# Rework of engine scheduling in the edge passes (pass A index staging, pass B one-hot building and window sums) and of the load step in the gate-and-norm phase

A Trainium2 kernel in raw Bass, reviewed for correctness before it was run.

## The reference

~~~python
import numpy as np
import jax
import jax.numpy as jnp
def _softmax(x, axis=-1):
    return jax.nn.softmax(x, axis=axis)
def _gelu(x):
    return jax.nn.gelu(x, approximate=True)
def _silu(x):
    return jax.nn.silu(x)
def _sigmoid(x):
    return jax.nn.sigmoid(x)
def _layernorm(x, axis=-1, eps=1e-05):
    m = jnp.mean(x, axis=axis, keepdims=True)
    v = jnp.var(x, axis=axis, keepdims=True)
    return (x - m) / jnp.sqrt(v + eps)
def _scatter_add(tgt, idx, src, axis=0):
    return tgt.at[idx].add(src)
def _segment_sum(src, seg, n):
    return jax.ops.segment_sum(src, seg, n)
kernel_name = 'mk_gnn_preln_d2_gnn_r8_50e8cd'
def setup_inputs(seed: int=0):
    np.random.seed(seed)
    _w = jnp.asarray
    def _rec_inputs():
        import jax
        import jax.numpy as jnp
        _gk = jax.random.key(seed)
        x = -0.000202 + 1 * jax.random.normal(jax.random.fold_in(_gk, 1), (12500, 128), jnp.float32)
        _s = jax.random.randint(jax.random.fold_in(_gk, 2), (100000,), 0, 12500, jnp.int32)
        _d = jax.random.randint(jax.random.fold_in(_gk, 3), (100000,), 0, 12500, jnp.int32)
        _loop = jnp.arange(12500, dtype=jnp.int32)
        src = jnp.concatenate([_s, _d, _loop])
        dst = jnp.concatenate([_d, _s, _loop])
        _o = jnp.argsort(dst, stable=True)
        src = src[_o]
        dst = dst[_o]
        edge_attr_128 = -8.16379e-05 + 0.999858 * jax.random.normal(jax.random.fold_in(_gk, 12), (212500, 128), jnp.float32)
        return (x, src, dst, edge_attr_128)
    x, src, dst, edge_attr_128 = _rec_inputs()
    def _L0_gnn_setup():
        import jax, jax.numpy as jnp
        import numpy as np
        N, IN, H, D = (6250, 128, 4, 32)
        HID = H * D
        E = 100000
        key = jax.random.key(seed)
        ks = jax.random.split(key, 16)
        s_in = 1.0 / np.sqrt(IN)
        s_g = 1.0 / np.sqrt(3 * HID)
        inp = {'feat': jax.random.normal(ks[0], (N, IN), jnp.float32), 'src': jax.random.randint(ks[1], (E,), 0, N, jnp.int32), 'dst': jax.random.randint(ks[2], (E,), 0, N, jnp.int32), 'Wq': jax.random.normal(ks[3], (IN, HID), jnp.float32) * s_in, 'bq': jnp.zeros((HID,), jnp.float32), 'Wk': jax.random.normal(ks[4], (IN, HID), jnp.float32) * s_in, 'bk': jnp.zeros((HID,), jnp.float32), 'Wv': jax.random.normal(ks[5], (IN, HID), jnp.float32) * s_in, 'bv': jnp.zeros((HID,), jnp.float32), 'Ws': jax.random.normal(ks[6], (IN, HID), jnp.float32) * s_in, 'bs': jnp.zeros((HID,), jnp.float32), 'Wg': jax.random.normal(ks[7], (3 * HID, 1), jnp.float32) * s_g, 'bg': jnp.zeros((1,), jnp.float32), 'gamma': jnp.ones((HID,), jnp.float32), 'beta': jnp.zeros((HID,), jnp.float32), 'alpha': jnp.asarray(0.25, jnp.float32)}
        return inp
    _L0_gnn_all = _L0_gnn_setup()
    _L0_gnn_in = {k: v for k, v in _L0_gnn_all.items() if k in ('Wq', 'bq', 'Wk', 'bk', 'Wv', 'bv', 'Ws', 'bs', 'Wg', 'bg', 'gamma', 'beta', 'alpha')}
    del _L0_gnn_all
    def _L1_gnn_setup():
        import jax, jax.numpy as jnp
        import numpy as np
        N_NODES = 6250
        N_EDGES = 100000
        D_IN = 128
        OUT = 128
        H = 4
        D = OUT // H
        NEG_SLOPE = 0.2
        def _leaky_relu(x):
            return jnp.where(x >= 0, x, NEG_SLOPE * x)
        def _edge_softmax(e, dst, n_nodes):
            m = jax.ops.segment_max(e, dst, num_segments=n_nodes)
            m = jnp.where(jnp.isfinite(m), m, 0.0)
            ex = jnp.exp(e - m[dst])
            s = jax.ops.segment_sum(ex, dst, num_segments=n_nodes)
            return ex / s[dst]
        key = jax.random.key(seed)
        ks = jax.random.split(key, 10)
        return {'X': jax.random.normal(ks[0], (N_NODES, D_IN), dtype=jnp.float32), 'X_edge': jax.random.normal(ks[1], (N_EDGES, D_IN), dtype=jnp.float32), 'W_src': jax.random.normal(ks[2], (OUT, D_IN), dtype=jnp.float32) * 0.05, 'W_dst': jax.random.normal(ks[3], (OUT, D_IN), dtype=jnp.float32) * 0.05, 'W_edge': jax.random.normal(ks[4], (OUT, D_IN), dtype=jnp.float32) * 0.05, 'attn_src': jax.random.normal(ks[5], (H, D), dtype=jnp.float32), 'attn_dst': jax.random.normal(ks[6], (H, D), dtype=jnp.float32), 'attn_edge': jax.random.normal(ks[7], (H, D), dtype=jnp.float32), 'src': jax.random.randint(ks[8], (N_EDGES,), 0, N_NODES, dtype=jnp.int32), 'dst': jax.random.randint(ks[9], (N_EDGES,), 0, N_NODES, dtype=jnp.int32)}
    _L1_gnn_all = _L1_gnn_setup()
    _L1_gnn_in = {k: v for k, v in _L1_gnn_all.items() if k in ('W_src', 'W_dst', 'W_edge', 'attn_src', 'attn_dst', 'attn_edge')}
    del _L1_gnn_all
    return {'x': x, 'src': src, 'dst': dst, 'edge_attr_128': edge_attr_128, 'L0_gnn_Wq': _L0_gnn_in['Wq'], 'L0_gnn_bq': _L0_gnn_in['bq'], 'L0_gnn_Wk': _L0_gnn_in['Wk'], 'L0_gnn_bk': _L0_gnn_in['bk'], 'L0_gnn_Wv': _L0_gnn_in['Wv'], 'L0_gnn_bv': _L0_gnn_in['bv'], 'L0_gnn_Ws': _L0_gnn_in['Ws'], 'L0_gnn_bs': _L0_gnn_in['bs'], 'L0_gnn_Wg': _L0_gnn_in['Wg'], 'L0_gnn_bg': _L0_gnn_in['bg'], 'L0_gnn_gamma': _L0_gnn_in['gamma'], 'L0_gnn_beta': _L0_gnn_in['beta'], 'L0_gnn_alpha': _L0_gnn_in['alpha'], 'L1_gnn_W_src': _L1_gnn_in['W_src'], 'L1_gnn_W_dst': _L1_gnn_in['W_dst'], 'L1_gnn_W_edge': _L1_gnn_in['W_edge'], 'L1_gnn_attn_src': _L1_gnn_in['attn_src'], 'L1_gnn_attn_dst': _L1_gnn_in['attn_dst'], 'L1_gnn_attn_edge': _L1_gnn_in['attn_edge']}
def reference(x, src, dst, edge_attr_128, L0_gnn_Wq, L0_gnn_bq, L0_gnn_Wk, L0_gnn_bk, L0_gnn_Wv, L0_gnn_bv, L0_gnn_Ws, L0_gnn_bs, L0_gnn_Wg, L0_gnn_bg, L0_gnn_gamma, L0_gnn_beta, L0_gnn_alpha, L1_gnn_W_src, L1_gnn_W_dst, L1_gnn_W_edge, L1_gnn_attn_src, L1_gnn_attn_dst, L1_gnn_attn_edge):
    import jax
    import jax.numpy as jnp
    def _L0_gnn_ref(feat, src, dst, Wq, bq, Wk, bk, Wv, bv, Ws, bs, Wg, bg, gamma, beta, alpha):
        import jax, jax.numpy as jnp
        import numpy as np
        N, IN, H, D = (6250, 128, 4, 32)
        HID = H * D
        E = 100000
        n = feat.shape[0]
        q = (feat @ Wq + bq).reshape(n, H, D)
        k = (feat @ Wk + bk).reshape(n, H, D)
        v = (feat @ Wv + bv).reshape(n, H, D)
        a = jnp.einsum('ehd,ehd->eh', q[src], k[dst]) / jnp.sqrt(jnp.float32(D))
        m = jax.ops.segment_max(a, dst, num_segments=n)
        m = jax.lax.stop_gradient(jnp.where(jnp.isfinite(m), m, 0.0))
        ex = jnp.exp(a - m[dst])
        denom = jax.ops.segment_sum(ex, dst, num_segments=n)
        denom = jnp.where(denom > 0, denom, 1.0)
        sa = ex / denom[dst]
        msg = v[src] * sa[:, :, None]
        agg = jax.ops.segment_sum(msg, dst, num_segments=n).reshape(n, HID)
        skip = feat @ Ws + bs
        g = jax.nn.sigmoid(jnp.concatenate([skip, agg, skip - agg], axis=-1) @ Wg + bg)
        rst = g * skip + (1.0 - g) * agg
        mu = rst.mean(-1, keepdims=True)
        var = rst.var(-1, keepdims=True)
        rst = (rst - mu) * jax.lax.rsqrt(var + 1e-05) * gamma + beta
        rst = jnp.where(rst >= 0, rst, alpha * rst)
        return rst
    def _L1_gnn_ref(X, X_edge, W_src, W_dst, W_edge, attn_src, attn_dst, attn_edge, src, dst):
        import jax, jax.numpy as jnp
        import numpy as np
        N_NODES = 6250
        N_EDGES = 100000
        D_IN = 128
        OUT = 128
        H = 4
        D = OUT // H
        NEG_SLOPE = 0.2
        def _leaky_relu(x):
            return jnp.where(x >= 0, x, NEG_SLOPE * x)
        def _edge_softmax(e, dst, n_nodes):
            m = jax.ops.segment_max(e, dst, num_segments=n_nodes)
            m = jnp.where(jnp.isfinite(m), m, 0.0)
            ex = jnp.exp(e - m[dst])
            s = jax.ops.segment_sum(ex, dst, num_segments=n_nodes)
            return ex / s[dst]
        n = X.shape[0]
        h_src = (X @ W_src.T).reshape(n, H, D)
        h_dst = (X @ W_dst.T).reshape(n, H, D)
        e_src = jnp.einsum('nhd,hd->nh', h_src, attn_src)
        e_dst = jnp.einsum('nhd,hd->nh', h_dst, attn_dst)
        e = _leaky_relu(e_src[src] + e_dst[dst])
        a = _edge_softmax(e, dst, n)
        m = a[:, :, None] * h_src[src]
        h_neigh = jax.ops.segment_sum(m, dst, num_segments=n)
        h_edge = (X_edge @ W_edge.T).reshape(-1, H, D)
        e_edge = jnp.einsum('ehd,hd->eh', h_edge, attn_edge)
        e2 = _leaky_relu(e_edge + e_dst[dst])
        a2 = _edge_softmax(e2, dst, n)
        h_edge_agg = jax.ops.segment_sum(a2[:, :, None] * h_edge, dst, num_segments=n)
        h = h_dst + h_neigh + h_edge_agg
        return h.reshape(n, H * D)
    h = jnp.maximum(_layernorm(x, axis=-1), 0.0)
    x = x + _L0_gnn_ref(h, src, dst, L0_gnn_Wq, L0_gnn_bq, L0_gnn_Wk, L0_gnn_bk, L0_gnn_Wv, L0_gnn_bv, L0_gnn_Ws, L0_gnn_bs, L0_gnn_Wg, L0_gnn_bg, L0_gnn_gamma, L0_gnn_beta, L0_gnn_alpha)
    h = jnp.maximum(_layernorm(x, axis=-1), 0.0)
    x = x + _L1_gnn_ref(h, edge_attr_128, L1_gnn_W_src, L1_gnn_W_dst, L1_gnn_W_edge, L1_gnn_attn_src, L1_gnn_attn_dst, L1_gnn_attn_edge, src, dst)
    return x
_drawn_inputs = setup_inputs
def setup_inputs(seed=0):
    import zlib
    import numpy as np
    out = dict(_drawn_inputs(seed))
    spreads = {'L0_gnn_bq': (0.0, 0.8),
     'L0_gnn_bk': (0.0, 0.759),
     'L0_gnn_bv': (0.0, 0.1),
     'L0_gnn_bs': (0.0, 0.1),
     'L0_gnn_gamma': (1.0, 0.2),
     'L0_gnn_beta': (0.0, 0.1)}
    factors = {}
    for name, (base, spread) in spreads.items():
        noise = np.random.default_rng([zlib.crc32(name.encode()), seed]).standard_normal(out[name].shape)
        drawn = base * np.exp(spread * noise) if base else spread * noise
        out[name] = jnp.asarray(drawn.astype(out[name].dtype))
    for name, factor in factors.items():
        out[name] = (out[name] * factor).astype(out[name].dtype)
    return out
~~~

## The kernel before

This version passed the check below.

Parts that the change does not touch are left out, as marked.

~~~python
from contextlib import ExitStack
import numpy as np
import concourse.bass as bass
from concourse import mybir
from concourse.alu_op_type import AluOpType as ALU
ACT = mybir.ActivationFunctionType
AX = mybir.AxisListType.X
F32 = mybir.dt.float32
I32 = mybir.dt.int32
P = 128
D = 128
H = 4
HD = D // H
GT = 4
CT = P // H
EPS = 1e-5
SLOPE = 0.2
BIG = 1e30
def sizes(n_nodes, n_edges):
    node_tiles = -(-(n_nodes + P + 1) // P)
    node_tiles += node_tiles % 2
    unit = P * P
    return node_tiles, -(-n_edges // unit) * P
def build(nc, A, n_nodes, n_edges):
    NT, ET = sizes(n_nodes, n_edges)
    NP = NT * P
    EP = ET * P
    G = ET // GT
    C = ET // CT
    ST = ET // P
    SL = ST * P
    assert G % 4 == 0 and G >= 12 and ET * H == C * P and C % GT == 0 and NP <= 2 * ET * H and 7 * SL <= NP
    def dram(name, shape):
        return nc.dram_tensor(name, shape, F32, kind="Internal").ap()
# ... lines 35 to 42 left out
    with ExitStack() as ctx:
        def sb(name, shape, dt=F32):
            return ctx.enter_context(nc.sbuf_tensor(name, shape, dt))
        phase_sems = []
        def sem(name):
            phase_sems.append(nc.alloc_semaphore(name=name))
# ... lines 49 to 56 left out
        X = sb("X", [P, NT, D])
        SUM = sb("SUM", [P, NP])
        W = sb("W", [P, 2 * ET * H])
        W1, W2 = W[:, 0:ET * H], W[:, ET * H:2 * ET * H]
        REL = sb("REL", [P, ET])
        SRC = sb("SRC", [P, ET], I32)
        SCR = sb("SCR", [P, 9472])
        ident = sb("ident", [P, P])
        iota_row = sb("iota_row", [P, P])
        psum = [ctx.enter_context(nc.psum_tensor(f"bank{i}", [P, 512], F32)) for i in range(8)]
# ... lines 67 to 73 left out
        def chained(eng, s):
# ... lines 75 to 79 left out
            return link
        def wait(eng, s, value):
            if not isinstance(value, int) or value > 0:
                eng.wait_ge(s, value)
        def done(eng, s, i, k, each=1):
            n = len(s)
            wait(eng, s[k % n], (i * (4 // n) + k // n + 1) * each)
        def loop(eng, n, body):
            body(0)
            if n > 1:
                with eng.Fori(1, n) as i:
                    body(i)
        def loop_ahead(eng, n, body):
            body(0, False)
            with eng.Fori(1, n - 1) as i:
                body(i, False)
            body(n - 1, True)
        def window_starts(eng, engine, first, i):
            return nc.values_load_multi_w_load_instructions(first[0:1, bass.ds(i * 4 * GT, 4 * GT)], engines=[engine],
                                                            min_val=0, max_val=n_nodes)[1]
        def cols(t, start, n):
            return t[:, bass.ds(start, n)]
        def setup():
# ... lines 103 to 107 left out
            with nc.Block() as block:
                @block.sync
                def _(sp):
                    sp.dma_start(SRC[:, :], A["src_tiles"]).then_inc(s_load, 16)
                    sp.dma_start(dst_i, A["dst_tiles"]).then_inc(s_load, 16)
                    sp.dma_start(first_i, A["tile_first"].partition_broadcast(P)).then_inc(s_load, 16)
                    for c in range(2):
                        ts = slice(c * NT // 2, (c + 1) * NT // 2)
                        sp.dma_start(X[:, ts, :], A["x"].rearrange("(t p) d -> p t d", p=P)[:, ts, :]).then_inc(s_load, 16)
                    sp.wait_ge(s_load, 5 * 16)
                @block.gpsimd
                def _(pool):
# ... lines 120 to 125 left out
                def _(dve):
                    link = chained(dve, s_chain)
                    dve.wait_ge(s_iota, 1)
                    link(nc.vector.tensor_copy(iota_row[:, :], iota_i))
                    dve.wait_ge(s_load, 5 * 16)
                    link(nc.vector.tensor_tensor(REL[:, :], dst_i, first_i, ALU.subtract))
        def moments(link, st, mean, dev, var, s_var):
# ... lines 133 to 140 left out
        def norm_stats(name, stats, scale_out, shift_out, tmp):
            s_stats, s_chain, s_var, s_std = (sem(f"{name}_{x}") for x in ("stats", "chain", "var", "std"))
            st = stats.rearrange("p (t k) -> p t k", k=6)
            with nc.Block() as block:
# ... lines 145 to 159 left out
                @block.scalar
                def _(act):
                    act.wait_ge(s_var, 1)
                    var = tmp[:, 2 * NT:3 * NT]
                    nc.scalar.activation(var, var, ACT.Sqrt).then_inc(s_std, 1)
        def node_tables(layer):
# ... lines 166 to 189 left out
            with nc.Block() as block:
                @block.sync
                def _(sp):
                    for to, of in loads:
                        sp.dma_start(to, of).then_inc(s_w, 16)
                    def step_sp(i):
                        for s in range(2):
                            wait(sp, s_out[s], i + 1)
                            for to, of in stores(bass.ds((i * 2 + s) * P, P), out[s]):
                                sp.dma_start(to, of).then_inc(s_stored[s], 16)
# ... lines 200 to 202 left out
                @block.scalar
                def _(act):
                    def step_act(i):
                        for s in range(2):
                            t = i * 2 + s
                            wait(act, s_T[s], i)
                            nc.scalar.activation(h[s], X[:, bass.ds(t, 1), :].rearrange("p a d -> p (a d)"),
                                                 ACT.Relu, bias=cols(shift, t, 1), scale=cols(scale, t, 1)).then_inc(s_h[s], 1)
                        for s in range(2):
                            wait(act, s_T[s], i + 1)
                            wait(act, s_mm[s], i)
                            nc.scalar.copy(hT[s], psum[s][:, 0:D]).then_inc(s_hT[s], 1)
                    loop(act, NT // 2, step_act)
                @block.tensor
                def _(pe):
                    pe.wait_ge(s_w, len(loads) * 16)
                    def step_pe(i):
                        for s in range(2):
                            wait(pe, s_h[s], i + 1)
                            wait(pe, s_hT[s], i)
                            nc.tensor.transpose(psum[s][:, 0:D], h[s], ident[:, :]).then_inc(s_T[s], 1)
                        for s in range(2):
                            wait(pe, s_hT[s], i + 1)
                            wait(pe, s_free[s], i)
                            nc.tensor.matmul(psum[2 + s][:, 0:width], hT[s], weights, start=True, stop=True).then_inc(s_mm[s], 1)
                    loop(pe, NT // 2, step_pe)
                @block.vector
                def _(dve):
                    dve.wait_ge(s_w, len(loads) * 16)
                    def step_dve(i):
                        for s in range(2):
                            bank, o = psum[2 + s], out[s]
                            wait(dve, s_mm[s], i + 1)
                            wait(dve, s_stored[s], i * each)
                            if layer == 0:
                                nc.vector.tensor_tensor(o, bank[:, :], extra, ALU.add).then_inc(s_out[s], 1)
                                wait(dve, s_out[s], i + 1)
                                dve.sem_inc(s_free[s], 1)
                            else:
                                at = X[:, bass.ds(i * 2 + s, 1), :].rearrange("p a d -> p (a d)")
                                nc.vector.tensor_copy(o[:, 0:D], bank[:, 0:D])
                                nc.vector.tensor_tensor(at, at, bank[:, D:2 * D], ALU.add)
                                wait(dve, s_out[1 - s], i + s)
                                nc.vector.tensor_tensor(prod, bank[:, 0:2 * D], extra, ALU.mult).then_inc(s_free[s], 1)
                                wait(dve, s_free[s], i + 1)
                                nc.vector.tensor_reduce(o[:, D:D + 2 * H], prod.rearrange("p (a d) -> p a d", d=HD), AX, ALU.add).then_inc(s_out[s], 1)
                    loop(dve, NT // 2, step_dve)
        def pass_a(layer):
# ... lines 251 to 258 left out
            window = [carve(GT * win) for _ in range(4)]
            onehot, onehotT = ([carve(GT * P) for _ in range(2)] for _ in range(2))
            work = [carve(GT * D if layer == 0 else 2 * GT * H) for _ in range(2)]
            index = [carve(GT).bitcast(I32) for _ in range(4)]
            xe = [carve(GT * P) for _ in range(4)] if layer == 1 else None
            if layer == 1:
                w_edge, blockdiag, w4 = carve(D), carve(H), carve(H)
            turn = carve(2)[0:1, :]
            first = SUM[0:1, 0:ET].bitcast(I32)
            s_first, s_prep, s_w4, s_zero, s_turn = (sem(f"{name}_{x}") for x in ("first", "prep", "w4", "zero", "turn"))
            s_index, s_got, s_kept, s_used = (sems(f"{name}_{x}", 4) for x in ("index", "got", "kept", "used"))
            s_win, s_side = (sems(f"{name}_{x}", 4) for x in ("window", "side"))
            s_hot, s_T, s_hotT, s_log = (sems(f"{name}_{x}", 2) for x in ("onehot", "T", "onehotT", "logits"))
            s_xe = sems(f"{name}_xedge", 4) if layer == 1 else None
            with nc.Block() as block:
                @block.sync
                def _(sp):
                    sp.dma_start(first, A["tile_first"]).then_inc(s_first, 16)
                    if layer == 1:
                        sp.dma_start(w_edge, A["W_edge"]).then_inc(s_prep, 16)
                        sp.wait_ge(s_zero, 1)
                        for h in range(H):
                            sp.dma_start(blockdiag[h * HD:(h + 1) * HD, h:h + 1],
                                         A["attn_edge"][h:h + 1, :].rearrange("a d -> d a")).then_inc(s_prep, 16)
                    sp.wait_ge(s_first, 16)
                    def step_sp(i):
                        starts = window_starts(sp, mybir.EngineType.SP, first, i)
                        for k in range(4):
                            g = i * 4 + k
                            done(sp, s_side, i, k - 4)
                            for j in range(GT):
                                sp.dma_start(window[k][:, j * win:(j + 1) * win], wtable[bass.ds(starts[k * GT + j], P), :]).then_inc(s_win[k], 16)
                            if layer == 1:
                                sp.dma_start(xe[k], A["xe_T"][:, bass.ds(g * GT * P, GT * P)]).then_inc(s_xe[k], 16)
                    loop(sp, G // 4, step_sp)
                @block.scalar
                def _(act):
                    def step_act(i):
                        for k in range(4):
                            done(act, s_got, i, k - 4, 16 * GT)
                            nc.scalar.copy(index[k], cols(SRC, (i * 4 + k) * GT, GT)).then_inc(s_index[k], 1)
                        for k in range(4):
                            done(act, s_T, i, k)
                            done(act, s_side, i, k - 2)
                            nc.scalar.copy(onehotT[k % 2], psum[k % 2][:, :]).then_inc(s_hotT[k % 2], 1)
                            done(act, s_got, i, k, 16 * GT)
                            kept = got[k].rearrange("p (t d) -> p t d", t=GT)[:, :, feat:feat + D]
                            to = gathered[bass.ds(i * 4 + k, 1), :, :].rearrange("a p (t d) -> (a p) t d", t=GT)
                            act.dma_start(to, kept).then_inc(s_kept[k], 16)
                    loop(act, G // 4, step_act)
                    for k in range(4):
                        act.wait_ge(s_kept[k], G // 4 * 16)
                @block.gpsimd
                def _(pool):
                    nc.gpsimd.memset(turn[:, 0:1], 0.0).then_inc(s_turn, 1)
                    pool.wait_ge(s_turn, 1)
                    def step_pool(i):
                        for k in range(4):
                            wait(pool, s_turn, i * 4 + k + 1)
                            done(pool, s_index, i, k)
                            done(pool, s_used, i, k - 4)
                            done(pool, s_kept, i, k - 4, 16)
                            nc.gpsimd.tensor_tensor(turn[:, 1:2], turn[:, 0:1], turn[:, 0:1], ALU.add).then_inc(s_turn, 1)
                            for j in range(GT):
                                pool.indirect_dma_start(out=got[k][:, j * row:(j + 1) * row], out_offset=None, in_=table,
                                                        in_offset=bass.IndirectOffsetOnAxis(ap=index[k][:, j:j + 1], axis=0)).then_inc(s_got[k], 16)
                    loop(pool, G // 4, step_pool)
                @block.tensor
                def _(pe):
                    if layer == 1:
                        pe.wait_ge(s_prep, 5 * 16)
                        nc.tensor.matmul(psum[4][:, 0:H], w_edge, blockdiag, start=True, stop=True).then_inc(s_w4, 1)
                        pe.wait_ge(s_w4, 2)
                    def transposes(i, k):
                        done(pe, s_hot, i, k)
                        done(pe, s_hotT, i, k - 2)
                        for j in range(GT):
                            last = nc.tensor.transpose(psum[k % 2][:, j * P:(j + 1) * P], onehot[k % 2][:, j * P:(j + 1) * P], ident[:, :])
                        last.then_inc(s_T[k % 2], 1)
                    def side(i, k):
                        done(pe, s_hotT, i, k)
                        done(pe, s_win, i, k, 16 * GT)
                        done(pe, s_used, i, k - 2)
                        bank, s = psum[2 + k % 2], k % 2
                        if layer == 1:
                            done(pe, s_xe, i, k, 16)
                        for j in range(GT):
# ... lines 346 to 348 left out
                            else:
# ... lines 350 to 353 left out
                                last = nc.tensor.matmul(o, xe[k][:, j * P:(j + 1) * P], w4, start=False, stop=True)
                        last.then_inc(s_side[k], 1)
                    transposes(0, 0)
                    def step_pe(i, last):
                        for k in range(4):
                            if not (last and k == 3):
# ... lines 360 to 363 left out
                def _(dve):
                    if layer == 1:
                        nc.vector.memset(blockdiag, 0.0).then_inc(s_zero, 1)
                        dve.wait_ge(s_w4, 1)
                        nc.vector.tensor_copy(w4, psum[4][:, 0:H]).then_inc(s_w4, 1)
                    def one_hots(i, k):
                        done(dve, s_T, i, k - 2)
                        rel = cols(REL, (i * 4 + k) * GT, GT).unsqueeze(2).broadcast_to([P, GT, P])
                        nc.vector.tensor_tensor(onehot[k % 2].rearrange("p (t n) -> p t n", t=GT), rel,
                                                iota_row[:, :].unsqueeze(1).broadcast_to([P, GT, P]), ALU.is_equal).then_inc(s_hot[k % 2], 1)
                    def logits(i, k):
                        done(dve, s_side, i, k)
# ... lines 376 to 379 left out
                        if layer == 0:
                            nc.vector.tensor_tensor(w.rearrange("p (t d) -> p t d", t=GT), rows[:, :, 0:D],
                                                    bank[:, :].rearrange("p (t d) -> p t d", t=GT), ALU.mult).then_inc(s_used[k], 1)
                            done(dve, s_used, i, k)
                            nc.vector.tensor_reduce(cols(W1, at, GT * H), w.rearrange("p (a d) -> p a d", d=HD), AX, ALU.add).then_inc(s_log[k % 2], 1)
                        else:
                            w1, w2 = w[:, 0:GT * H], w[:, GT * H:2 * GT * H]
# ... lines 387 to 390 left out
                            nc.vector.scalar_tensor_tensor(cols(W1, at, GT * H), w1, SLOPE, w1, ALU.mult, ALU.max)
                            nc.vector.scalar_tensor_tensor(cols(W2, at, GT * H), w2, SLOPE, w2, ALU.mult, ALU.max).then_inc(s_log[k % 2], 1)
                    one_hots(0, 0)
                    def step_dve(i, last):
                        for k in range(4):
                            if not (last and k == 3):
# ... lines 397 to 399 left out
        def transpose_all(name, src, dst):
            stage = SCR[:, SCR.shape[1] - GT * P:]
            s_stage, s_T, s_copied = (sem(f"{name}_{x}") for x in ("stage", "T", "copied"))
            with nc.Block() as block:
                @block.scalar
                def _(act):
                    def step_act(i):
                        wait(act, s_T, i)
                        nc.scalar.copy(stage, cols(src, i * GT * P, GT * P)).then_inc(s_stage, 1)
                    loop(act, C // GT, step_act)
                @block.tensor
                def _(pe):
                    def step_pe(i):
                        wait(pe, s_stage, i + 1)
                        wait(pe, s_copied, i)
                        for j in range(GT):
                            last = nc.tensor.transpose(psum[0][:, j * P:(j + 1) * P], stage[:, j * P:(j + 1) * P], ident[:, :])
                        last.then_inc(s_T, 1)
                    loop(pe, C // GT, step_pe)
                @block.vector
                def _(dve):
                    def step_dve(i):
                        wait(dve, s_T, i + 1)
                        nc.vector.tensor_copy(cols(dst, i * GT * P, GT * P), psum[0][:, :]).then_inc(s_copied, 1)
                    loop(dve, C // GT, step_dve)
        def edge_softmax(name, W, scale):
            carve = Carve()
            keep_prev, keep_next, head_part, tail_part, cost = (carve(SL) for _ in range(5))
# ... lines 428 to 440 left out
            with nc.Block() as block:
# ... lines 442 to 457 left out
                def _(dve):
# ... lines 459 to 477 left out
                    def carries(per_strip, none, op0, op1):
# ... lines 479 to 484 left out
                        v.tensor_tensor_scan(strip_b[0:1, 0:P][:, ::-1], per_strip[0:1, P:2 * P][:, ::-1],
                                             psum[0][0:1, P:2 * P][:, ::-1], none, op0, op1).then_inc(s_strips, 1)
                        dve.wait_ge(s_Tstrips, turns[0] - 1)
                        link(v.tensor_copy(carry, psum[1][:, 0:2]))
# ... lines 489 to 512 left out
                @block.scalar
                def _(act):
                    for h in range(H):
                        act.wait_ge(s_sub, h + 1)
                        nc.scalar.activation(heads[:, h, :], heads[:, h, :], ACT.Exp, scale=scale).then_inc(s_exp, 1)
                @block.tensor
                def _(pe):
                    for n in range(1 + 2 * H):
                        ends = (flags[:, 0:1], flags[:, 1:2]) if n == 0 else (fwd[:, SL - 1:SL], bwd[:, 0:1])
                        pe.wait_ge(s_ends, n + 1)
                        nc.tensor.transpose(psum[0][0:1, 0:P], ends[0], ident[:, :])
                        nc.tensor.transpose(psum[0][0:1, P:2 * P], ends[1], ident[:, :]).then_inc(s_Tends, 1)
                        if n:
                            pe.wait_ge(s_strips, n)
                            nc.tensor.transpose(psum[1][:, 0:1], strip_f[0:1, 0:P], ident[0:1, 0:1])
                            nc.tensor.transpose(psum[1][:, 1:2], strip_b[0:1, 1:P + 1], ident[0:1, 0:1]).then_inc(s_Tstrips, 1)
            transpose_all(f"{name}_in", rows, W)
        def pass_b(layer):
            name = f"b{layer}"
            carve = Carve()
            kept = [carve(GT * D) for _ in range(4)]
            onehot, msg = ([carve(GT * P) for _ in range(2)] for _ in range(2))
            if layer == 1:
                xe, total = ([carve(GT * P) for _ in range(n)] for n in (4, 2))
                w_edge_T = carve(D)
            first = carve(ET)[0:1, :].bitcast(I32)
            s_first = sem(f"{name}_first")
            s_kept = sems(f"{name}_kept", 4)
            s_msg = sems(f"{name}_msg", 4)
            s_hot, s_sum = (sems(f"{name}_{x}", 2) for x in ("onehot", "sum"))
            s_add, s_zero = sem(f"{name}_add"), sem(f"{name}_zero")
            if layer == 1:
                s_xe, s_he = (sems(f"{name}_{x}", 4) for x in ("xedge", "hedge"))
                s_me, s_total = (sems(f"{name}_{x}", 2) for x in ("msgedge", "total"))
            s_read = s_sum if layer == 0 else s_total
            full = msg if layer == 0 else total
            with nc.Block() as block:
                @block.sync
                def _(sp):
                    sp.dma_start(first, A["tile_first"]).then_inc(s_first, 16)
                    if layer == 1:
                        sp.dma_start(w_edge_T, A["W_edge_T"]).then_inc(s_first, 16)
                    def step_sp(i):
                        for k in range(4):
                            g = i * 4 + k
                            done(sp, s_msg, i, k - 4)
                            sp.dma_start(kept[k], gathered[bass.ds(g, 1), :, :].rearrange("a p n -> (a p) n")).then_inc(s_kept[k], 16)
                            if layer == 1:
                                done(sp, s_he, i, k - 4)
                                sp.dma_start(xe[k], A["xe_T"][:, bass.ds(g * GT * P, GT * P)]).then_inc(s_xe[k], 16)
                    loop(sp, G // 4, step_sp)
                by_head = lambda t: t.rearrange("p (a d) -> p a d", d=HD)
                def weights_of(t, i, k):
                    return cols(t, (i * 4 + k) * GT * H, GT * H).unsqueeze(2).broadcast_to([P, GT * H, HD])
                @block.gpsimd
                def _(pool):
                    def step_pool(i):
                        for k in range(4):
                            done(pool, s_kept, i, k, 16)
                            done(pool, s_read, i, k - 2)
                            nc.gpsimd.tensor_tensor(by_head(msg[k % 2]), by_head(kept[k]), weights_of(W1, i, k), ALU.mult).then_inc(s_msg[k], 1)
                    loop(pool, G // 4, step_pool)
                @block.tensor
                def _(pe):
                    def edges(i, k):
                        done(pe, s_xe, i, k, 16)
                        done(pe, s_me, i, k - 2)
                        for j in range(GT):
                            last = nc.tensor.matmul(psum[4 + k % 2][:, j * D:(j + 1) * D], xe[k % 4][:, j * P:(j + 1) * P], w_edge_T, start=True, stop=True)
                        last.then_inc(s_he[k % 4], 1)
                    if layer == 1:
                        pe.wait_ge(s_first, 32)
                    if layer == 1:
                        edges(0, 0)
                    def step_pe(i, last_turn):
                        for k in range(4):
                            if layer == 1 and not (last_turn and k == 3):
                                edges(i, k + 1)
                            done(pe, s_hot, i, k)
                            done(pe, s_msg if layer == 0 else s_total, i, k)
                            wait(pe, s_add, (i * 4 + k - 1) * GT)
                            for j in range(GT):
                                last = nc.tensor.matmul(psum[k % 2][:, j * P:(j + 1) * P], full[k % 2][:, j * D:(j + 1) * D],
                                                        onehot[k % 2][:, j * P:(j + 1) * P], start=True, stop=True)
                            last.then_inc(s_sum[k % 2], 1)
                    loop_ahead(pe, G // 4, step_pe)
                @block.vector
                def _(dve):
                    nc.vector.memset(SUM[:, :], 0.0).then_inc(s_zero, 1)
                    dve.wait_ge(s_zero, 1)
                    dve.wait_ge(s_first, 32 if layer == 1 else 16)
                    def one_hots(i, k):
                        done(dve, s_sum, i, k - 2)
                        rel = cols(REL, (i * 4 + k) * GT, GT).unsqueeze(2).broadcast_to([P, GT, P])
                        nc.vector.tensor_tensor(onehot[k % 2].rearrange("p (t n) -> p t n", t=GT), rel,
                                                iota_row[:, :].unsqueeze(1).broadcast_to([P, GT, P]), ALU.is_equal).then_inc(s_hot[k % 2], 1)
                    def edge_messages(i, k):
                        done(dve, s_he, i, k)
                        done(dve, s_sum, i, k - 2)
                        nc.vector.tensor_tensor(by_head(total[k % 2]), by_head(psum[4 + k % 2][:, :]), weights_of(W2, i, k), ALU.mult).then_inc(s_me[k % 2], 1)
                        done(dve, s_msg, i, k)
                        done(dve, s_me, i, k)
                        nc.vector.tensor_tensor(total[k % 2], total[k % 2], msg[k % 2], ALU.add).then_inc(s_total[k % 2], 1)
                    def add(i, k, starts):
                        done(dve, s_sum, i, k)
                        for j in range(GT):
                            t = (i * 4 + k) * GT + j
                            wait(dve, s_add, t)
                            w = SUM[:, bass.ds(starts[k * GT + j], P)]
                            last = nc.vector.tensor_tensor(w, w, psum[k % 2][:, j * P:(j + 1) * P], ALU.add).then_inc(s_add, 1)
                    def ahead(i, k):
                        one_hots(i, k)
                        if layer == 1:
                            edge_messages(i, k)
                    ahead(0, 0)
                    def step_dve(i, last):
                        starts = window_starts(dve, mybir.EngineType.DVE, first, i)
                        for k in range(4):
                            if not (last and k == 3):
                                ahead(i, k + 1)
                            add(i, k, starts)
                    loop_ahead(dve, G // 4, step_dve)
        def sums_to_rows(name, onto_x):
            carve = Carve()
            stage = [carve(P) for _ in range(2)]
            s_stage, s_T, s_copied = (sems(f"{name}_{x}", 2) for x in ("stage", "T", "copied"))
            with nc.Block() as block:
                @block.scalar
                def _(act):
                    def step_act(i):
                        for s in range(2):
                            wait(act, s_T[s], i)
                            nc.scalar.copy(stage[s], cols(SUM, (i * 2 + s) * P, P)).then_inc(s_stage[s], 1)
                    loop(act, NT // 2, step_act)
                @block.tensor
                def _(pe):
                    def step_pe(i):
                        for s in range(2):
                            wait(pe, s_stage[s], i + 1)
                            wait(pe, s_copied[s], i)
                            nc.tensor.transpose(psum[s][:, 0:P], stage[s], ident[:, :]).then_inc(s_T[s], 1)
                    loop(pe, NT // 2, step_pe)
                @block.vector
                def _(dve):
                    def step_dve(i):
                        for s in range(2):
                            wait(dve, s_T[s], i + 1)
                            if onto_x:
                                x = X[:, bass.ds(i * 2 + s, 1), :].rearrange("p a d -> p (a d)")
                                nc.vector.tensor_tensor(x, x, psum[s][:, 0:P], ALU.add).then_inc(s_copied[s], 1)
                            else:
                                nc.vector.tensor_copy(cols(SUM, (i * 2 + s) * P, P), psum[s][:, 0:P]).then_inc(s_copied[s], 1)
                    loop(dve, NT // 2, step_dve)
        def gate_and_norm():
            chunk_tiles = max(n for n in range(1, NT + 1) if NT % n == 0 and n * D <= SCR.shape[1] // 2)
            carve = Carve()
            tmp = carve(chunk_tiles * D)
            wg, gamma, beta = carve(3 * D), carve(D), carve(D)
            z, dev, var, mean = carve(NT), carve(NT), carve(NT), carve(NT)
            stats = carve(6 * NT)
            alpha, neg_bg = carve(1), carve(1)
            skip = W[:, 0:NP]
            s_load, s_chain, s_z, s_e, s_stats, s_var, s_std = (sem(f"g_{x}") for x in ("load", "chain", "z", "e", "stats", "var", "std"))
            t3 = lambda t: t.rearrange("p (t d) -> p t d", d=D)
            with nc.Block() as block:
                @block.sync
                def _(sp):
                    sp.dma_start(t3(skip), skip_table.rearrange("(t p) d -> p t d", p=P)).then_inc(s_load, 16)
                    for to, of in ((wg, A["Wg"].rearrange("n a -> (n a)")), (gamma, A["gamma"]), (beta, A["beta"]), (alpha, A["alpha"]), (neg_bg, A["bg"])):
                        sp.dma_start(to, of.partition_broadcast(P)).then_inc(s_load, 16)
                    sp.wait_ge(s_load, 6 * 16)
                @block.scalar
                def _(act):
                    act.wait_ge(s_z, 1)
                    nc.scalar.activation(z, z, ACT.Exp, scale=-1.0).then_inc(s_e, 1)
                    act.wait_ge(s_var, 1)
                    nc.scalar.activation(var, var, ACT.Sqrt).then_inc(s_std, 1)
                @block.vector
                def _(dve):
                    link, v = chained(dve, s_chain), nc.vector
                    over = lambda row, n: row.unsqueeze(1).broadcast_to([P, n, D])
                    spread = lambda col, n: col.unsqueeze(2).broadcast_to([P, n, D])
                    dve.wait_ge(s_load, 6 * 16)
                    for c in range(NT // chunk_tiles):
                        n = chunk_tiles
                        sl, ts = slice(c * n * D, (c + 1) * n * D), slice(c * n, (c + 1) * n)
                        sk, agg = skip[:, sl], SUM[:, sl]
                        link(v.tensor_tensor(t3(tmp), t3(sk), over(wg[:, 0:D], n), ALU.mult))
                        link(v.tensor_reduce(z[:, ts], t3(tmp), AX, ALU.add))
                        link(v.tensor_tensor(t3(tmp), t3(agg), over(wg[:, D:2 * D], n), ALU.mult))
                        link(v.tensor_reduce(var[:, ts], t3(tmp), AX, ALU.add))
                        link(v.tensor_tensor(sk, sk, agg, ALU.subtract))
                        link(v.tensor_tensor(t3(tmp), t3(sk), over(wg[:, 2 * D:3 * D], n), ALU.mult))
                        link(v.tensor_reduce(dev[:, ts], t3(tmp), AX, ALU.add))
                    link(v.tensor_tensor(z, z, var, ALU.add))
                    link(v.scalar_tensor_tensor(z, z, neg_bg, dev, ALU.add, ALU.add))
                    dve.sem_inc(s_z, 1)
                    dve.wait_ge(s_e, 1)
                    link(v.tensor_scalar(z, z, 1.0, None, ALU.add))
                    link(v.reciprocal(z, z))
                    link(v.tensor_tensor(t3(skip), t3(skip), spread(z, NT), ALU.mult))
                    link(v.tensor_tensor(SUM[:, :], SUM[:, :], skip, ALU.add))
                    st = stats.rearrange("p (t k) -> p t k", k=6)
                    for t in range(NT):
                        v.bn_stats(stats[:, 6 * t:6 * t + 6], SUM[:, t * D:(t + 1) * D]).then_inc(s_stats, 1)
                    dve.wait_ge(s_stats, NT)
                    moments(link, st, mean, dev, var, s_var)
                    dve.wait_ge(s_std, 1)
                    link(v.reciprocal(var, var))
                    link(v.tensor_tensor(t3(SUM[:, :]), t3(SUM[:, :]), spread(mean, NT), ALU.subtract))
                    link(v.tensor_tensor(t3(SUM[:, :]), t3(SUM[:, :]), spread(var, NT), ALU.mult))
                    link(v.tensor_tensor(t3(SUM[:, :]), t3(SUM[:, :]), over(gamma, NT), ALU.mult))
                    link(v.tensor_tensor(t3(SUM[:, :]), t3(SUM[:, :]), over(beta, NT), ALU.add))
                    link(v.tensor_scalar(skip, SUM[:, :], 0.0, alpha, ALU.min, ALU.mult))
                    link(v.scalar_tensor_tensor(SUM[:, :], SUM[:, :], 0.0, skip, ALU.max, ALU.add))
                    flat = X[:, :, :].rearrange("p t d -> p (t d)")
                    link(v.tensor_tensor(flat, flat, SUM[:, :], ALU.add))
        def store():
            s_stored = sem("o_stored")
            whole, rest = n_nodes // P, n_nodes % P
            with nc.Block() as block:
# ... lines 734 to 753 left out
def kernel(x, src, dst, edge_attr_128, L0_gnn_Wq, L0_gnn_bq, L0_gnn_Wk, L0_gnn_bk, L0_gnn_Wv, L0_gnn_bv,
# ... lines 755 to 759 left out
    NT, ET = sizes(n_nodes, n_edges)
# ... lines 761 to 785 left out
    for name, a in arrays.items():
        a = np.ascontiguousarray(a)
        ins[f"in_{name}"] = a
        A[name] = nc.dram_tensor(f"in_{name}", a.shape, mybir.dt.from_np(a.dtype), kind="ExternalInput").ap()
    A["out"] = nc.dram_tensor("out", (n_nodes, D), F32, kind="ExternalOutput").ap()
# ... lines 791 to 794 left out
~~~

## The change

The change takes work off the Vector engine's critical path. In pass A the Scalar engine stages each gather index four groups ahead, as soon as the gather that used the slot has landed. In pass B the Scalar engine builds the one-hot matrices as Relu(1 - |rel - iota|), and the Vector engine interleaves edge-message work with the four window additions. The gate phase's wait on its loads is restated for both the Sync and Vector engines.

~~~diff
--- before.py
+++ after.py
@@ -292,21 +292,24 @@
                                 sp.dma_start(xe[k], A["xe_T"][:, bass.ds(g * GT * P, GT * P)]).then_inc(s_xe[k], 16)
                     loop(sp, G // 4, step_sp)
                 @block.scalar
                 def _(act):
-                    def step_act(i):
-                        for k in range(4):
-                            done(act, s_got, i, k - 4, 16 * GT)
-                            nc.scalar.copy(index[k], cols(SRC, (i * 4 + k) * GT, GT)).then_inc(s_index[k], 1)
+                    def stage_index(i, k):
+                        nc.scalar.copy(index[k % 4], cols(SRC, (i * 4 + k) * GT, GT)).then_inc(s_index[k % 4], 1)
+                    for k in range(4):
+                        stage_index(0, k)
+                    def step_act(i, last):
                         for k in range(4):
                             done(act, s_T, i, k)
                             done(act, s_side, i, k - 2)
                             nc.scalar.copy(onehotT[k % 2], psum[k % 2][:, :]).then_inc(s_hotT[k % 2], 1)
                             done(act, s_got, i, k, 16 * GT)
                             kept = got[k].rearrange("p (t d) -> p t d", t=GT)[:, :, feat:feat + D]
                             to = gathered[bass.ds(i * 4 + k, 1), :, :].rearrange("a p (t d) -> (a p) t d", t=GT)
                             act.dma_start(to, kept).then_inc(s_kept[k], 16)
-                    loop(act, G // 4, step_act)
+                            if not last:
+                                stage_index(i, k + 4)
+                    loop_ahead(act, G // 4, step_act)
                     for k in range(4):
                         act.wait_ge(s_kept[k], G // 4 * 16)
                 @block.gpsimd
                 def _(pool):
@@ -531,17 +534,18 @@
             name = f"b{layer}"
             carve = Carve()
             kept = [carve(GT * D) for _ in range(4)]
             onehot, msg = ([carve(GT * P) for _ in range(2)] for _ in range(2))
+            apart = carve(GT * P)
             if layer == 1:
                 xe, total = ([carve(GT * P) for _ in range(n)] for n in (4, 2))
                 w_edge_T = carve(D)
             first = carve(ET)[0:1, :].bitcast(I32)
             s_first = sem(f"{name}_first")
             s_kept = sems(f"{name}_kept", 4)
             s_msg = sems(f"{name}_msg", 4)
             s_hot, s_sum = (sems(f"{name}_{x}", 2) for x in ("onehot", "sum"))
-            s_add, s_zero = sem(f"{name}_add"), sem(f"{name}_zero")
+            s_add, s_zero, s_apart = (sem(f"{name}_{x}") for x in ("add", "zero", "apart"))
             if layer == 1:
                 s_xe, s_he = (sems(f"{name}_{x}", 4) for x in ("xedge", "hedge"))
                 s_me, s_total = (sems(f"{name}_{x}", 2) for x in ("msgedge", "total"))
             s_read = s_sum if layer == 0 else s_total
@@ -563,8 +567,23 @@
                     loop(sp, G // 4, step_sp)
                 by_head = lambda t: t.rearrange("p (a d) -> p a d", d=HD)
                 def weights_of(t, i, k):
                     return cols(t, (i * 4 + k) * GT * H, GT * H).unsqueeze(2).broadcast_to([P, GT * H, HD])
+                @block.scalar
+                def _(act):
+                    def step_act(i):
+                        for k in range(4):
+                            wait(act, s_apart, 2 * (i * 4 + k))
+                            for j in range(GT):
+                                last = nc.scalar.activation(apart[:, j * P:(j + 1) * P], iota_row[:, :], ACT.Abs, scale=-1.0,
+                                                            bias=cols(REL, (i * 4 + k) * GT + j, 1))
+                            last.then_inc(s_apart, 1)
+                            act.wait_ge(s_apart, 2 * (i * 4 + k) + 1)
+                            done(act, s_sum, i, k - 2)
+                            nc.scalar.activation(onehot[k % 2], apart, ACT.Relu, scale=-1.0, bias=1.0).then_inc(s_hot[k % 2], 1)
+                            act.wait_ge(s_hot[k % 2], i * 2 + k // 2 + 1)
+                            act.sem_inc(s_apart, 1)
+                    loop(act, G // 4, step_act)
                 @block.gpsimd
                 def _(pool):
                     def step_pool(i):
                         for k in range(4):
@@ -600,38 +619,37 @@
                 def _(dve):
                     nc.vector.memset(SUM[:, :], 0.0).then_inc(s_zero, 1)
                     dve.wait_ge(s_zero, 1)
                     dve.wait_ge(s_first, 32 if layer == 1 else 16)
-                    def one_hots(i, k):
-                        done(dve, s_sum, i, k - 2)
-                        rel = cols(REL, (i * 4 + k) * GT, GT).unsqueeze(2).broadcast_to([P, GT, P])
-                        nc.vector.tensor_tensor(onehot[k % 2].rearrange("p (t n) -> p t n", t=GT), rel,
-                                                iota_row[:, :].unsqueeze(1).broadcast_to([P, GT, P]), ALU.is_equal).then_inc(s_hot[k % 2], 1)
                     def edge_messages(i, k):
                         done(dve, s_he, i, k)
                         done(dve, s_sum, i, k - 2)
                         nc.vector.tensor_tensor(by_head(total[k % 2]), by_head(psum[4 + k % 2][:, :]), weights_of(W2, i, k), ALU.mult).then_inc(s_me[k % 2], 1)
+                    def all_messages(i, k):
                         done(dve, s_msg, i, k)
                         done(dve, s_me, i, k)
                         nc.vector.tensor_tensor(total[k % 2], total[k % 2], msg[k % 2], ALU.add).then_inc(s_total[k % 2], 1)
-                    def add(i, k, starts):
-                        done(dve, s_sum, i, k)
-                        for j in range(GT):
-                            t = (i * 4 + k) * GT + j
-                            wait(dve, s_add, t)
-                            w = SUM[:, bass.ds(starts[k * GT + j], P)]
-                            last = nc.vector.tensor_tensor(w, w, psum[k % 2][:, j * P:(j + 1) * P], ALU.add).then_inc(s_add, 1)
-                    def ahead(i, k):
-                        one_hots(i, k)
-                        if layer == 1:
-                            edge_messages(i, k)
-                    ahead(0, 0)
+                    def add(i, k, j, starts):
+                        t = (i * 4 + k) * GT + j
+                        wait(dve, s_add, t)
+                        w = SUM[:, bass.ds(starts[k * GT + j], P)]
+                        nc.vector.tensor_tensor(w, w, psum[k % 2][:, j * P:(j + 1) * P], ALU.add).then_inc(s_add, 1)
+                    if layer == 1:
+                        edge_messages(0, 0)
+                        all_messages(0, 0)
                     def step_dve(i, last):
                         starts = window_starts(dve, mybir.EngineType.DVE, first, i)
                         for k in range(4):
-                            if not (last and k == 3):
-                                ahead(i, k + 1)
-                            add(i, k, starts)
+                            ahead = layer == 1 and not (last and k == 3)
+                            if ahead:
+                                edge_messages(i, k + 1)
+                            done(dve, s_sum, i, k)
+                            add(i, k, 0, starts)
+                            add(i, k, 1, starts)
+                            if ahead:
+                                all_messages(i, k + 1)
+                            add(i, k, 2, starts)
+                            add(i, k, 3, starts)
                     loop_ahead(dve, G // 4, step_dve)
         def sums_to_rows(name, onto_x):
             carve = Carve()
             stage = [carve(P) for _ in range(2)]
@@ -679,9 +697,9 @@
                 def _(sp):
                     sp.dma_start(t3(skip), skip_table.rearrange("(t p) d -> p t d", p=P)).then_inc(s_load, 16)
                     for to, of in ((wg, A["Wg"].rearrange("n a -> (n a)")), (gamma, A["gamma"]), (beta, A["beta"]), (alpha, A["alpha"]), (neg_bg, A["bg"])):
                         sp.dma_start(to, of.partition_broadcast(P)).then_inc(s_load, 16)
-                    sp.wait_ge(s_load, 6 * 16)
+                    sp.wait_ge(s_load, 5 * 16)
                 @block.scalar
                 def _(act):
                     act.wait_ge(s_z, 1)
                     nc.scalar.activation(z, z, ACT.Exp, scale=-1.0).then_inc(s_e, 1)
@@ -691,9 +709,9 @@
                 def _(dve):
                     link, v = chained(dve, s_chain), nc.vector
                     over = lambda row, n: row.unsqueeze(1).broadcast_to([P, n, D])
                     spread = lambda col, n: col.unsqueeze(2).broadcast_to([P, n, D])
-                    dve.wait_ge(s_load, 6 * 16)
+                    dve.wait_ge(s_load, 5 * 16)
                     for c in range(NT // chunk_tiles):
                         n = chunk_tiles
                         sl, ts = slice(c * n * D, (c + 1) * n * D), slice(c * n, (c + 1) * n)
                         sk, agg = skip[:, sl], SUM[:, sl]
~~~

## The check

The check is the build for the chip, then a run in the instruction-level simulator with its race detector on. The run must end, and the outputs must be finite and agree with the reference within bounds. The ways it can end:

A. it passes
B. a data race: two accesses to the same memory (SBUF, PSUM or DRAM) that nothing orders, a PSUM bank conflict among them
C. a semaphore race: a wait that different increments can meet, or an increment or clear that is not ordered with a wait and can change what the wait sees
D. deadlock or hang: instructions wait on each other for ever, whether the build finds the cycle, the simulator stops, or the run times out
E. NaN or inf turns up in an output or on the way
F. wrong values: finite, but they differ from the reference by more than the check allows
G. a read of memory that was never written or still holds another tile's data, or an access out of bounds
H. the build refuses the kernel: no space, an operand or instruction that the hardware rules do not allow, or a check of the builder such as low-precision accumulation
I. the chip stops the program with an error

## The review, before the run

Sizes: ET = 13 * 128 = 1664, G = 416, so every four-group loop has 104 trips. NT = 100.

**Gate phase loads (least trusted).** The Sync engine issues `sp.dma_start(t3(skip), ...)` and then five broadcasts (`wg, gamma, beta, alpha, neg_bg`). Each ends in `.then_inc(s_load, 16)`, so the total is 6 * 16 = 96. Both waits now read `wait_ge(s_load, 5 * 16)`, which is 80.

Any five completed DMAs can meet 80, and so can partial counts from all six. The Trainium skill's page on DMA bandwidth and descriptors says that completion is not FIFO per issuing engine, and that a shared semaphore proves nothing below the full count.

The `skip` load moves 128 x 12800 floats, about 6.5 MB, against a few KB for the others. The five small loads can therefore meet the wait alone. The Vector engine then reads `t3(sk)`, and later overwrites it in place with `tensor_tensor(sk, sk, agg, ALU.subtract)`, while the load is in flight. If completion happened to be in order, `neg_bg` would be the unordered load, and `scalar_tensor_tensor(z, z, neg_bg, dev, ...)` reads it.

No later line waits for 96. The Sync engine's own wait is also 80, so the phase's end is not ordered after the sixth increment by that wait either. The old 6 * 16 was correct. The 5 * 16 in `setup` is right there, because that phase has five loads.

**Pass A index slots.** `stage_index(i, k + 4)` rewrites `index[k]` after `done(act, s_got, i, k, 16 * GT)`, so all four gathers that read it have finished. `s_index[k]` reaches 1 in the prologue and i + 2 after trip i. Pool waits for i + 1. `last` suppresses the stage past column 1663. The Scalar engine gains no new wait, and no index copy stands behind more of its waits than before, so there is no new cycle. Safe.

**Pass B one-hots.** REL and iota hold integers, so Relu(1 - |rel - iota|) is exactly 1 or 0, as `is_equal` was. `bias=cols(REL, ..., 1)` has the same form as the `shift` bias in `node_tables`. `bias=1.0` is a new immediate and a small build risk.

`s_apart` rises by two per group. `wait_ge(s_apart, 2 * (i * 4 + k) + 1)` covers the read of `apart`. The `sem_inc` after the `s_hot` wait covers its reuse. Only the last of four activations increments, which relies on in-order completion, as the two Vector writes in pass A's `logits` already do.

`onehot[k % 2]` is rewritten after `done(act, s_sum, i, k - 2)`, when its matmuls are over. `s_hot` reaches i*2 + k//2 + 1, the value that both the Scalar and Tensor engines expect. Safe.

**Pass B Vector order, layer 1.** Step k needs `s_he` for k+1. The Tensor engine issues `edges(i, k + 1)` before it waits for `s_total` of k, and that was produced in step k-1. `all_messages(k+1)` needs `s_msg`. Pool needs `s_total` of k-1 for it, which is already met. No cycle.

`total[(k+1)%2]` is overwritten only after `s_sum` of k-1. The in-place add waits on `s_me` and `s_msg`.

**PSUM.** Sum banks 0/1 are guarded by `wait(pe, s_add, (i * 4 + k - 1) * GT)`, which counts every addition through group k-2. Edge banks 4/5 are guarded by `s_me`. Splitting the additions keeps the count of four per group. Safe.

**Layer 0.** Without `ahead`, the Vector engine only waits on `s_sum` and adds. `s_first` is still waited on before `window_starts`. Safe.

**Space.** Layer 1 carves 2048 + 2048 + 512 + 2048 + 1024 + 128 + 1664 = 9472 columns, exactly SCR's width. It fits.

**How it surfaces.** Six unordered increments feed a wait that five can satisfy. The ambiguity lies in the semaphore itself and appears at the wait or at the sixth increment, ahead of the `neg_bg` read. If the detector treats one queue's DMAs as ordered, or meets the `skip` read first, it reports a data race instead.

Chances: A 2%, B 35%, C 55%, D 1%, E 1%, F 2%, G 1%, H 2%, I 1%.

Forecast: C

## The result

The version failed with a semaphore race.

~~~text
SemaphoreRace: SP (I-3705) waits for semaphore $100 g_load >= 80, which can be met by SP (I-3486) (incremented it to 16), SP (I-3487) (incremented it to 32), SP (I-3488) (incremented it to 48), SP (I-3489) (incremented it to 64), SP (I-3490) (incremented it to 80) and also by SP (I-3487) (incremented it to 32), SP (I-3488) (incremented it to 48), SP (I-3489) (incremented it to 64), SP (I-3490) (incremented it to 80), SP (I-3491) (incremented it to 96): on hardware the wait may pass after either.
~~~

## The repair

A later version passed the same check. Against the failing version:

~~~diff
--- before.py
+++ after.py
@@ -692,31 +692,31 @@
             skip = W[:, 0:NP]
             s_load, s_chain, s_z, s_e, s_stats, s_var, s_std = (sem(f"g_{x}") for x in ("load", "chain", "z", "e", "stats", "var", "std"))
             t3 = lambda t: t.rearrange("p (t d) -> p t d", d=D)
             with nc.Block() as block:
                 @block.sync
                 def _(sp):
                     sp.dma_start(t3(skip), skip_table.rearrange("(t p) d -> p t d", p=P)).then_inc(s_load, 16)
                     for to, of in ((wg, A["Wg"].rearrange("n a -> (n a)")), (gamma, A["gamma"]), (beta, A["beta"]), (alpha, A["alpha"]), (neg_bg, A["bg"])):
                         sp.dma_start(to, of.partition_broadcast(P)).then_inc(s_load, 16)
-                    sp.wait_ge(s_load, 5 * 16)
+                    sp.wait_ge(s_load, 6 * 16)
                 @block.scalar
                 def _(act):
                     act.wait_ge(s_z, 1)
                     nc.scalar.activation(z, z, ACT.Exp, scale=-1.0).then_inc(s_e, 1)
                     act.wait_ge(s_var, 1)
                     nc.scalar.activation(var, var, ACT.Sqrt).then_inc(s_std, 1)
                 @block.vector
                 def _(dve):
                     link, v = chained(dve, s_chain), nc.vector
                     over = lambda row, n: row.unsqueeze(1).broadcast_to([P, n, D])
                     spread = lambda col, n: col.unsqueeze(2).broadcast_to([P, n, D])
-                    dve.wait_ge(s_load, 5 * 16)
+                    dve.wait_ge(s_load, 6 * 16)
                     for c in range(NT // chunk_tiles):
                         n = chunk_tiles
                         sl, ts = slice(c * n * D, (c + 1) * n * D), slice(c * n, (c + 1) * n)
                         sk, agg = skip[:, sl], SUM[:, sl]
                         link(v.tensor_tensor(t3(tmp), t3(sk), over(wg[:, 0:D], n), ALU.mult))
                         link(v.tensor_reduce(z[:, ts], t3(tmp), AX, ALU.add))
                         link(v.tensor_tensor(t3(tmp), t3(agg), over(wg[:, D:2 * D], n), ALU.mult))
                         link(v.tensor_reduce(var[:, ts], t3(tmp), AX, ALU.add))
                         link(v.tensor_tensor(sk, sk, agg, ALU.subtract))
~~~

## Which parts matter

Each of these was run through the same check:

- only the part of the repair at lines 701 to 701 (from `sp.wait_ge(s_load, 5 * 16)`) of the failing version: failed with a semaphore race ("SemaphoreRace: DVE (I-3502) waits for semaphore $100 g_load >= 80, which can be met by SP (I-3486) (incremented it to 16), SP (I-3487) (incremented it to 32), SP (I-3488) (incremented it to 48), SP (I-3489) (incremented it to 64), SP (I-3490) (incremented it to 80) and also by SP (I-3487) (incremented it to 32), SP (I-3488) (incremented it to 48), SP (I-3489) (incremented it to 64), SP (I-3490) (incremented it to 80), SP (I-3491) (incremented it to 96): on hardware the wait may pass after either.")
- only the part of the repair at lines 713 to 713 (from `dve.wait_ge(s_load, 5 * 16)`) of the failing version: failed with a semaphore race, as before

## Why

**The fault.** In `gate_and_norm` the Sync engine starts six loads on one semaphore. The first is `sp.dma_start(t3(skip), skip_table.rearrange("(t p) d -> p t d", p=P)).then_inc(s_load, 16)`. The loop after it starts five more, for `wg`, `gamma`, `beta`, `alpha` and `neg_bg`. The total is 6 * 16 = 96.

The change lowered both waits on that semaphore to 5 * 16 = 80: `sp.wait_ge(s_load, 5 * 16)` and `dve.wait_ge(s_load, 5 * 16)`. No line of the phase waits for 96.

**How the message arises.** 80 is five increments out of six, and nothing orders the completions of the six loads. The tool lists two sets that both meet `g_load >= 80`. One is I-3486 to I-3490, which leaves out the last increment. The other is I-3487 to I-3491, which leaves out the first.

The phase has exactly six DMAs, and the six instruction numbers run in sequence. In code order I-3486 is therefore the `skip` load and I-3491 the `neg_bg` load. The "incremented it to" values are those of the simulated run; the second set shows that the checker does not take that order as guaranteed.

A passed wait thus proves neither that `skip` has arrived nor that `neg_bg` has. The Vector engine uses both: `link(v.tensor_tensor(t3(tmp), t3(sk), over(wg[:, 0:D], n), ALU.mult))` reads `skip`, and `link(v.scalar_tensor_tensor(z, z, neg_bg, dev, ALU.add, ALU.add))` reads `neg_bg`. The run stopped on the ambiguous wait, before any data race was reported.

**The repair.** Both waits return to `6 * 16`. Only all six increments together reach 96, so the set that meets the wait is unique and every load is covered. This is a cure: the Vector engine's reads are now ordered after every load they use.

The runs of parts show that both lines are needed for this check. With only line 701 repaired, the same message came from the Vector engine's wait, I-3502, with the same two sets. With only line 713 repaired, the check still failed with a semaphore race "as before". The Vector wait is the one that directly protects the data. The Sync wait guards no later read inside its own block, but it is still a wait that different increments can meet.

**What is unrelated.** The repair leaves the rest of the change as it was: the index staging in pass A, the one-hots built by the Scalar engine in pass B, and the new order of the Vector engine's additions. The repaired version passed with all of it, so none of it is needed to explain the failure.

**Not settled.** The evidence does not say why the Sync wait I-3705 was reported ahead of the Vector wait I-3502, although its number is higher. Nor does it show whether a data race on `skip` or `neg_bg` would have been reported had the run gone on. What the end of the block does with a sixth increment still outstanding is not visible in the printed code.

## On a chip

Yes, it can do harm: the Vector engine may start on `skip`, about 6.5 MB against about 0.3 MB written by the other five loads together (a few KB of source, broadcast to 128 partitions), while it is still arriving, and the late data may also overwrite the in-place `tensor_tensor(sk, sk, agg, ALU.subtract)`. This rests on the code and on the Trainium skill's page "DMA: Bandwidth & Descriptors", which says that DMAs need not complete in issue order and that loads sharing a semaphore can fill each other's count. No chip run is shown.

## The review in hindsight

The review was right in cause and letter. The deciding step was to count the increments of the phase, "the total is 6 * 16 = 96", against the new threshold of 80, and then to refuse the reading that the first five loads in code order are the five that meet it: "Any five completed DMAs can meet 80".

It also compared the line with the `5 * 16` in `setup` and showed that the same number is correct there, since that phase has five loads: three tables and two halves of `X`. That kept a plausible-looking constant from passing as consistent.

The 35% left for a data race came from doubt about how the detector orders one queue's DMAs and about whether it would meet the `skip` read first. The message answers the first for the wait: the set without I-3486 is accepted as possible. No flaw in the review's reasoning shows in the runs, and the parts it closed as safe passed with the repaired version.

## What to carry to other kernels

When a change touches a wait on a semaphore shared by several DMAs whose completions nothing orders, count every `then_inc` on it that can have been issued by the time the wait is passed, earlier loop iterations included, and check that the wait equals that total. A smaller threshold names no particular load: issue order does not say which transfers have landed. Check every engine that waits on that semaphore, since here repairing either wait alone still failed.
